# A change to a kernel

A Trainium2 kernel in raw Bass. Each change is traced through the code before it is run; then its result is given, and at the end why.

## The inputs

From the reference program:

~~~python
kernel_name = 'mk_cond_seq_d2_seqx_r4_5a59b3'
~~~

The reference program's inputs, by name, type and shape:

~~~text
x: float32 [16, 256, 256]
cond_1024: float32 [16, 256]
fside_BxSxS_0: float32 [16, 256, 256]
mask_BxS_bk0: bool [16, 256]
L0_cond_sigmas: float32 [8, 1]
L0_cond_center_shift: float32 [8, 1]
L0_cond_gamma: float32 [256]
L0_cond_beta: float32 [256]
L1_cond_attn_norm_w: float32 [256]
L1_cond_qkv_w: float32 [768, 256]
L1_cond_qkv_b: float32 [768]
L1_cond_out_w: float32 [256, 256]
L1_cond_out_b: float32 [256]
L1_cond_film_w: float32 [512, 256]
L1_cond_film_b: float32 [512]
L1_cond_sq_norm_w: float32 [256]
L1_cond_s_norm_w: float32 [256]
L1_cond_mha_in_w: float32 [768, 256]
L1_cond_mha_in_b: float32 [768]
L1_cond_mha_out_w: float32 [256, 256]
L1_cond_mha_out_b: float32 [256]
L1_cond_gate_w: float32 [256, 512]
L1_cond_gate_b: float32 [256]
L1_cond_ffn_norm_w: float32 [256]
L1_cond_gu_w: float32 [2048, 256]
L1_cond_gu_b: float32 [2048]
L1_cond_down_w: float32 [256, 1024]
L1_cond_down_b: float32 [256]
~~~

## The kernel

This version passes the check below. Parts that the changes do not touch are left out, as marked.

~~~python
import math
from contextlib import ExitStack
import numpy as np
import concourse.bass as bass
from concourse import mybir
F32 = mybir.dt.float32
U8 = mybir.dt.uint8
ALU = mybir.AluOpType
ACT = mybir.ActivationFunctionType
AX = mybir.AxisListType
P = 128
B = 16
L = 256
C = 256
KN = 8
TAPS = 15
NT = 2
# ... lines 18 to 22 left out
NPAIR = KN // 2
# ... lines 24 to 28 left out
def shape_tables():
# ... lines 30 to 50 left out
    out = {"t_F": F, "t_FT": F.T, "t_W": W, "t_taps": taps, "t_avg": avg, "t_eye": np.eye(P),
           "t_cos": rope(c16), "t_sin": rope(s16)}
    return {n: np.ascontiguousarray(a.astype(np.float32)) for n, a in out.items()}
def tiles(v):
    return v.rearrange("(t p) n -> p t n", p=P)
def at(b, per, n):
    return b * per + n
def build(nc, d, out):
    with ExitStack() as ctx:
        psum = ctx.enter_context(nc.psum_tensor("bank", [P, 8 * 512], F32))
        ps = [psum[:, 512 * i:512 * (i + 1)] for i in range(8)]
        def sb(name, shape, dt=F32):
# ... lines 63 to 69 stand in the diff
        QR = sb("QR", [P, NT, B])
        qg = sb("qg", [P, NT, B])
        RG = sb("RG", [P, L])
        BP = sb("BP", [P, L])
        filmG = sb("filmG", [P, NT, B])
        filmS = sb("filmS", [P, NT, B])
        keybias = sb("keybias", [P, NT, B])
        vrow = sb("vrow", [P, B])
        w_qkv = sb("w_qkv", [P, NT, 3 * L])
        w_out = sb("w_out", [P, NT, L])
        w_min = sb("w_min", [P, NT, 3 * L])
        w_mout = sb("w_mout", [P, NT, L])
        w_gate = sb("w_gate", [P, 4, L])
        w_gu = sb("w_gu", [P, NT, 2 * HID])
        w_down = sb("w_down", [P, MT, L])
# ... lines 85 to 93 left out
        n_s = sb("n_s", [P, NT])
        n_ffn = sb("n_ffn", [P, NT])
        mhalf = sb("mhalf", [P, NT])
        weights_in = sem("weights_in")
        layer1 = [(w_qkv[:], tiles(d["qkv_wT"])), (w_out[:], tiles(d["out_wT"])),
                  (w_min[:], tiles(d["mha_in_wT"])), (w_mout[:], tiles(d["mha_out_wT"])),
                  (w_gate[:], tiles(d["gate_wT"])), (w_gu[:], tiles(d["gu_wT"])),
                  (w_down[:], tiles(d["down_wT"])),
# ... lines 102 to 105 left out
                  (n_s[:], d["s_norm_w"]), (n_ffn[:], d["ffn_norm_w"])]
        with ExitStack() as first_ctx:
            def sb1(name, shape, dt=F32):
# ... lines 109 to 114 stand in the diff
            avg = sb1("avg", [P, P])
            q16 = sb1("q16", [B, L])
# ... lines 117 to 128 left out
            sT8 = sb1("sT8", [P, NT, KN, B])
# ... lines 130 to 143 left out
            half = sb1("half", [P, P + 1])
            mf = sb1("mf", [B, C])
# ... lines 146 to 152 stand in the diff
            tables_in = sem1("tables_in")
            x_in = [sem1(f"x_in{i}") for i in range(2)]
            xT_ps, xT_sb, blur_in = sem1("xT_ps"), sem1("xT_sb"), sem1("blur_in")
            D_ps, D_sb = sem1("D_ps"), sem1("D_sb")
            consts = sem1("consts")
            q_ps, q_sb, qr_ps, qr_sb = sem1("q_ps"), sem1("q_sb"), sem1("qr_ps"), sem1("qr_sb")
            film_ps, film_th = sem1("film_ps"), sem1("film_th")
            mask_ok, maskT_ps, maskT_sb = sem1("mask_ok"), sem1("maskT_ps"), sem1("maskT_sb")
            q8_sb, s_sb, sb_ps = sem1("q8_sb"), sem1("s_sb"), sem1("sb_ps")
            step = sem1("step")
            gz_ok, ge_ok = sem1("gz_ok"), sem1("ge_ok")
            blur_ok, blurT_ps, blurT_sb = sem1("blur_ok"), sem1("blurT_ps"), sem1("blurT_sb")
            V_ps, at0_ok, mean_ps = sem1("V_ps"), sem1("at0_ok"), sem1("mean_ps")
# ... lines 166 to 173 stand in the diff
                     (avg[:], d["t_avg"]), (m8[:], d["mask"]),
                     (gamma[:], d["gamma"]), (beta[:], d["beta"]),
                     (n_attn[:], d["attn_norm_w"]), (filmW[:], tiles(d["film_wT"])),
# ... lines 177 to 180 left out
            def _(sp):
                for dst, src in small[0::2]:
                    sp.dma_start(dst, src).then_inc(tables_in, 16)
                for s in range(2):
                    sp.dma_start(xb[:, s], tiles(d["x"][s])).then_inc(x_in[s], 16)
                with sp.Fori(0, B // 2 - 1) as two:
# ... lines 187 to 192 stand in the diff
                    pool.dma_start(sig[i * B:(i + 1) * B, :],
                                   d["sigmas"][i].partition_broadcast(B)).then_inc(blur_in, 16)
# ... lines 195 to 204 left out
            def _(act):
# ... lines 206 to 209 left out
                for ft in range(NT):
                    nc.scalar.activation(film[:, 0, ft, :], ps[6][:, ft * B:(ft + 1) * B], ACT.Tanh,
                                         bias=filmB[:, ft:ft + 1]).then_inc(film_th, 1)
                for ft in range(NT):
                    a = nc.scalar.activation(filmS[:, ft, :], ps[6][:, (2 + ft) * B:(3 + ft) * B], ACT.Identity,
                                             bias=filmB[:, 2 + ft:3 + ft])
                a.then_inc(film_th, 1)
                act.wait_ge(gz_ok, 1)
                nc.scalar.activation(g[:], g[:], ACT.Exp, scale=-0.5, accum_out=gs[:, 3:4]).then_inc(ge_ok, 1)
                with act.Fori(0, B // 2) as two:
                    for s in range(2):
                        act.wait_ge(xT_ps, two * 2 + s + 1)
                        for lt in range(NT):
                            nc.scalar.activation(xT[:, bass.ds(two * 2 + s, 1), lt, :], ps[s][:, lt * C:(lt + 1) * C], ACT.Copy,
                                                 accum_out=csum[:, lt, bass.ds(two * 2 + s, 1)]).then_inc(xT_sb, 1)
# ... lines 225 to 227 left out
                nc.scalar.activation(w[:], w[:], ACT.Tanh, scale=0.05).then_inc(th_ok, 1)
                with act.Fori(0, B) as b:
# ... lines 230 to 242 stand in the diff
                for lt in range(NT):
                    m = nc.tensor.transpose(ps[7][:, lt * B:(lt + 1) * B], q16[:, lt * P:(lt + 1) * P], eye[0:B, 0:B])
                m.then_inc(q_ps, 1)
                pe.wait_ge(mask_ok, 1)
                for t in range(NT):
                    m = nc.tensor.transpose(ps[5][:, t * B:(t + 1) * B], mf[:, t * P:(t + 1) * P], eye[0:B, 0:B])
                m = nc.tensor.matmul(ps[5][:, 2 * B:3 * B], allpad[:, 1:2].broadcast_to([B, P]), eye[0:B, 0:B],
# ... lines 250 to 252 left out
                for mt in range(4):
                    for kt in range(NT):
                        m = nc.tensor.matmul(ps[6][:, mt * B:(mt + 1) * B], filmW[:, kt, mt * P:(mt + 1) * P],
                                             qT[:, kt, :], start=(kt == 0), stop=(kt == 1))
# ... lines 257 to 277 left out
                def spectrum_x(s, batch):
                    pe.wait_ge(xT_sb, batch * 2 + 6)
                    pe.wait_ge(D_sb, batch + 1)
# ... lines 281 to 316 left out
                with pe.Fori(0, B) as b:
                    for pr in range(NPAIR):
                        pe.wait_ge(E_ok, at(b, NPAIR, pr + 1))
                        for lt in range(NT):
                            pe.wait_ge(abs_ok, at(b, 8, 2 * pr + lt + 1))
# ... lines 322 to 324 left out
                            m.then_inc(y_ps, 1)
                pe.wait_ge(bn_ok, 2)
                for n in range(2):
                    for lt in range(NT):
                        m = nc.tensor.matmul(ps[4 + n][:, lt * P:(lt + 1) * P],
                                             st[:, 5 + n, lt:lt + 1].broadcast_to([P, P]), eye[:],
# ... lines 331 to 333 left out
            def _(dve):
# ... lines 335 to 338 left out
                    dve.wait_ge(step, n[0])
                dve.sem_inc(D_sb, 2)
# ... lines 341 to 347 stand in the diff
                link(nc.vector.tensor_scalar(allpad[:, 1:2], allpad[:, 0:1], -1.0, 1.0, ALU.mult, ALU.add))
                nc.vector.tensor_scalar(mf[:], mf[:], allpad[:, 1:2], NEG, ALU.mult, ALU.mult).then_inc(mask_ok, 1)
# ... lines 350 to 355 left out
                nc.vector.tensor_copy(QR[:], ps[4][:, 0:2 * B]).then_inc(qr_sb, 1)
                dve.wait_ge(film_th, 3)
                link(nc.vector.tensor_scalar(film[:, 1], film[:, 0], 0.1, 1.0, ALU.mult, ALU.add))
# ... lines 359 to 361 left out
                for lt in range(NT):
                    v = nc.vector.tensor_copy(qT8[:, lt], qT[:, lt, :].unsqueeze(1).broadcast_to([P, KN, B]))
                v.then_inc(q8_sb, 1)
                dve.wait_ge(blur_in, 16 * 2 * KN)
# ... lines 366 to 442 left out
                nc.vector.tensor_copy(wT[:, 0], ps[3][:, 0:P]).then_inc(wT_sb, 1)
                nc.vector.tensor_copy(wT[:, 1], ps[3][:, P:2 * P]).then_inc(wT_sb, 1)
# ... lines 445 to 447 left out
                def spectrum(b, pr, batch):
                    dve.wait_ge(y_ps, at(b, 8, 2 * pr + 2))
                    for kt in range(NT):
                        for j in range(2):
                            e = nc.vector.tensor_scalar(
                                E[:, pr % 2, kt, j, :], D[:, bass.ds(batch, 1), kt, :],
                                wT[:, kt, 2 * pr + j, bass.ds(batch, 1)], QR[:, kt, bass.ds(batch, 1)],
                                ALU.mult, ALU.add)
                    e.then_inc(E_ok, 1)
                def turn(b, last=False):
                    for pr in range(NPAIR):
                        if pr < NPAIR - 1:
                            spectrum(b, pr + 1, b)
# ... lines 461 to 467 stand in the diff
                                in1=xT[:, bass.ds(b, 1), lt, :].broadcast_to([P, 2, C]),
                                op0=ALU.mult, op1=ALU.add,
                                accum_out=sums[:, lt, bass.ds(b * NPAIR + pr, 1)]).then_inc(o_ok, 1)
                spectrum(0, 0, 0)
# ... lines 472 to 478 stand in the diff
                nc.vector.tensor_scalar(st[:, 0, :], st[:, 0, :], 1.0 / N, None, ALU.mult)
                link(nc.vector.tensor_scalar(st[:, 1, :], st[:, 1, :], 1.0 / N, BN_EPS, ALU.mult, ALU.add))
# ... lines 481 to 487 left out
                for lt in range(NT):
                    nc.vector.tensor_scalar(qg[:, lt, :], qT[:, lt, :], st[:, 5, lt:lt + 1], None, ALU.mult)
# ... lines 490 to 495 left out
        with ExitStack() as second_ctx:
            def sb2(name, shape, dt=F32):
                return second_ctx.enter_context(nc.sbuf_tensor(name, shape, dt))
            def sem2(name):
# ... lines 500 to 508 stand in the diff
            qgs = sb2("qgs", [P, NT])
            QGB = sb2("QGB", [P, L])
            score = sb2("score", [P, NT, KN])
# ... lines 512 to 541 left out
            orec = sb2("orec", [P, 4, NT * 4])
            O = sb2("O", [P, NT, L])
# ... lines 544 to 552 stand in the diff
            poolstep = sem2("poolstep")
            ms_ok = [sem2(f"ms_ok{i}") for i in range(4)]
            mse_ok = [sem2(f"mse_ok{i}") for i in range(4)]
            rs_ok = [sem2(f"rs_ok{i}") for i in range(4)]
            kb_ok, mobv_ok, tok0b_ok, tok2b_ok = sem2("kb_ok"), sem2("mobv_ok"), sem2("tok0b_ok"), sem2("tok2b_ok")
            srcT_ps, srcT_ok, kv_ps, kv_ok = sem2("srcT_ps"), sem2("srcT_ok"), sem2("kv_ps"), sem2("kv_ok")
            X1_ok, X1T_ps, X1T_ok = sem2("X1_ok"), sem2("X1T_ps"), sem2("X1T_ok")
            qkv_ps, qk_ok, v_ok, rsin_ok, rcos_ok, qp_ok = (sem2(n) for n in
                ("qkv_ps", "qk_ok", "v_ok", "rsin_ok", "rcos_ok", "qp_ok"))
            QKT_ps, QKT_ok = sem2("QKT_ps"), sem2("QKT_ok")
            S_ps, max_ok, qmax_ps, qmax_ok, St_ps, Pt_ok, O_ps = (sem2(n) for n in
                ("S_ps", "max_ok", "qmax_ps", "qmax_ok", "St_ps", "Pt_ok", "O_ps"))
            Oh_ok, Og_ps, div_ok, O_ok = (sem2(n) for n in
                ("Oh_ok", "Og_ps", "div_ok", "O_ok"))
            OT_ps, OT_ok = sem2("OT_ps"), sem2("OT_ok")
            att_ps, tok1_ok, tok1T_ps, tok1T_ok = sem2("att_ps"), sem2("tok1_ok"), sem2("tok1T_ps"), sem2("tok1T_ok")
            X2T_ok, cq_ps, cq_ok = sem2("X2T_ok"), sem2("cq_ps"), sem2("cq_ok")
            upd_ps, upd_ok, updT_ps, updT_ok = sem2("upd_ps"), sem2("upd_ok"), sem2("updT_ps"), sem2("updT_ok")
            gate_ps, z_ok, zt_ok, tok2_ok = sem2("gate_ps"), sem2("z_ok"), sem2("zt_ok"), sem2("tok2_ok")
            X3_ok, X3T_ps, X3T_ok = sem2("X3_ok"), sem2("X3T_ps"), sem2("X3T_ok")
            gu_ps, act_ok, prod2_ok, hid_ok, down_ps, res_ok = (sem2(n) for n in
                ("gu_ps", "act_ok", "prod2_ok", "hid_ok", "down_ps", "res_ok"))
            clear_ok = sem2("clear_ok")
            NG = 8
            NW = 16
            FIRST_MIX_BANKS = (0, 1, 2, 3, 0, 1, 2, 3)
            MIX_BANKS = (5, 6, 7, 7, 7, 6, 7, 1)
            OUT_BANKS, QUERY_BANKS, MOUT_BANKS, GATE_BANKS = (2, 0), (2, 1), (2, 1), (3, 0)
            HEAD_BANKS = (4, 5, 6, 7)
            def after(b):
                return (b + 1) % B
            def turned(engine, t, e):
                def places(v, odd):
                    return v[:, t, :].rearrange("p (n e) -> p n e", e=2)[:, :, odd]
                return engine.tensor_tensor(places(QKr, e), places(QK, 1 - e), places(rope_sin, e), ALU.mult)
# ... lines 588 to 608 stand in the diff
                nc.gpsimd.memset(QP[:], 0.0).then_inc(poolstep, 1)
                for a in range(2):
# ... lines 611 to 613 left out
                nc.gpsimd.memset(QP[:, :, H:2 * H, MAX_COL:MAX_COL + 1], 1.0).then_inc(pads_ok, 1)
                nc.gpsimd.memset(QP[:, :, 0:H, ONE_COL:ONE_COL + 1], 1.0).then_inc(pads_ok, 1)
# ... lines 616 to 633 stand in the diff
                    nb = b + 1
                    pool.wait_ge(tok0_ok, b + 1)
                    nc.gpsimd.tensor_tensor(tok0b[:], tok0[:], b_out[:].unsqueeze(1).broadcast_to([P, NT, L]),
                                            ALU.add).then_inc(tok0b_ok, 1)
                    pool.wait_ge(rope_in, 32)
# ... lines 639 to 643 left out
                    for t in range(NT):
                        c = nc.gpsimd.tensor_copy(
# ... lines 646 to 663 stand in the diff
                    mean_to_rstd(nb, 1)
            @block.scalar
            def _(act):
                def squares_of(n, t, ready=None):
                    for tt in range(NT):
                        if ready:
# ... lines 670 to 686 stand in the diff
                        a_ = nc.scalar.activation(score[:, ct, :], score[:, ct, :], ACT.Exp, bias=smax[:, ct:ct + 1],
                                                  accum_out=ssum[:, ct:ct + 1])
                    a_.then_inc(sexp_ok, 1)
                def heads_T_out(b, a):
                    for g4 in range(4):
                        act.wait_ge(QKT_ps, at(b, 8, 4 * a + g4 + 1))
                        nc.scalar.activation(QKT[:, g4, :], ps[HEAD_BANKS[g4]][:], ACT.Copy).then_inc(QKT_ok, 1)
                def maxima_out(b, a, g):
                    act.wait_ge(qmax_ps, at(b, NG, 4 * a + g + 1))
                    nc.scalar.activation(QKT[:, g, 0:C], ps[4][:, 0:C], ACT.Copy).then_inc(qmax_ok, 1)
                def exponents(b, a, g, pair):
                    act.wait_ge(St_ps, at(b, NW, 8 * a + 2 * g + pair + 1))
                    if g >= 2 and pair == 0:
                        act.wait_ge(O_ps, at(b, NG, 4 * a + g - 1))
                    nc.scalar.activation(Pt[:, g % 2, 2 * pair:2 * pair + 2].rearrange("p j t c -> p (j t c)"),
                                         psum[:, 4 * 512:6 * 512], ACT.Exp).then_inc(Pt_ok, 1)
                def values_out(b, a, g):
                    act.wait_ge(O_ps, at(b, NG, 4 * a + g + 1))
                    nc.scalar.activation(Oh[:, g % 2], ps[6][:, 0:C], ACT.Copy).then_inc(Oh_ok, 1)
                def attention(b, a, early, between):
# ... lines 707 to 711 left out
                    for g in range(1, 4):
                        early(g)
                        maxima_out(b, a, g)
                        values_out(b, a, g - 1)
                        exponents(b, a, g, 0)
# ... lines 717 to 748 stand in the diff
                            for ft in range(NT):
                                s_ = nc.scalar.activation(srcT[:, ft, :], ps[7][:, ft * C:(ft + 1) * C], ACT.Copy,
                                                          scale=n_s[:, ft:ft + 1])
                            s_.then_inc(srcT_ok, 1)
# ... lines 753 to 762 stand in the diff
                    act.wait_ge(tok1T_ps, b + 1)
                    for ft in range(NT):
                        a_ = nc.scalar.activation(XT[:, ft, :], ps[5][:, ft * C:(ft + 1) * C], ACT.Copy,
# ... lines 766 to 780 stand in the diff
                    act.wait_ge(updT_ps, b + 1)
                    nc.scalar.activation(updT[:], ps[5][:], ACT.Copy).then_inc(updT_ok, 1)
# ... lines 783 to 789 stand in the diff
                                             scale=n_ffn[:, ft:ft + 1]).then_inc(X3T_ok, 1)
                    for m in range(MT):
# ... lines 792 to 794 left out
                        nc.scalar.activation(th[:, m % 2, :], ps[m % 4][:, 0:C], ACT.Tanh, scale=0.5,
                                             bias=b_guh[:, m:m + 1])
                        nc.scalar.activation(val[:, m % 2, :], ps[m % 4][:, C:2 * C], ACT.Identity, scale=0.5,
# ... lines 798 to 805 stand in the diff
            @block.tensor
            def _(pe):
                def turn(bank, t, done, ready=None):
                    for tt in range(NT):
                        if ready:
                            pe.wait_ge(ready[0], at(ready[1], NT, tt + 1))
                        for ft in range(NT):
                            m = nc.tensor.transpose(ps[bank][:, ft * C + tt * P:ft * C + (tt + 1) * P],
                                                    t[:, tt, ft * P:(ft + 1) * P], eye[:])
                    m.then_inc(done, 1)
                def project(bank, col, tt, xT, wt, lo, n):
                    for kt in range(NT):
                        m = nc.tensor.matmul(ps[bank][:, col:col + n], xT[:, kt, tt * P:(tt + 1) * P],
                                             wt[:, kt, lo:lo + n], start=(kt == 0), stop=(kt == NT - 1))
                    return m
                def gain_rows(m):
                    pe.wait_ge(qgs_ok, m + 1)
                    for lt in range(NT):
# ... lines 824 to 838 stand in the diff
                            for tt in range(NT):
                                h0 = part * H + 4 * g4
                                m = nc.tensor.transpose(
                                    ps[HEAD_BANKS[g4]][:, part * C + tt * P:part * C + (tt + 1) * P],
                                    QP[:, tt, h0:h0 + 4, :].rearrange("p h e -> p (h e)"), eye[:])
# ... lines 844 to 873 left out
                def values(b, a, g):
# ... lines 875 to 890 left out
                def attention(b, a, fill):
# ... lines 892 to 898 left out
                    for g in range(1, 4):
                        if g < 3:
                            scores(b, a, g + 1)
                        else:
                            fill("last maxima")
                        turn_maxima(b, a, g)
                        values(b, a, g - 1)
                        scores_T(b, a, g, 0)
                        turn_values(b, a, g - 1)
                        fill("pair", g)
                        scores_T(b, a, g, 1)
                    fill("last exponents")
                    values(b, a, 3)
                    fill("last values")
                    turn_values(b, a, 3)
# ... lines 914 to 934 stand in the diff
                    pe.wait_ge(v_ok, at(b, 2, 2))
                    turn_heads(b, 0)
# ... lines 937 to 984 stand in the diff
                    pe.wait_ge(OT_ok, at(b, 2, 2))
# ... lines 986 to 992 stand in the diff
                                pe.wait_ge(updT_ok, b + 1)
                            xT_ = tok1T if kt < 2 else updT
# ... lines 995 to 1003 stand in the diff
                                pe.wait_ge(hid_ok, at(b, MT, m_ - 3))
                            for part in range(2):
                                for kt in range(NT):
                                    if m_ == 0 and part == 0:
                                        pe.wait_ge(X3T_ok, at(b, NT, kt + 1))
                                    c0 = part * HID + m_ * P
                                    m = nc.tensor.matmul(ps[m_ % 4][:, part * C:(part + 1) * C],
                                                         w_gu[:, kt, c0:c0 + P], XT[:, kt, :],
                                                         start=(kt == 0), stop=(kt == 1))
# ... lines 1013 to 1021 left out
            def _(dve):
                def gain(m, batch):
                    nc.vector.tensor_copy(qgs[:], qg[:, :, bass.ds(batch, 1)]).then_inc(qgs_ok, 1)
# ... lines 1025 to 1027 left out
                def scores_of(m, i):
                    dve.wait_ge(o2_ok, at(m, KN, i + 1))
                    if i == 0:
                        dve.wait_ge(QGB_ok, m + 1)
                    for ct in range(NT):
                        if i >= 1:
                            dve.wait_ge(dot_ok, at(m, NT * KN, NT * (i - 1) + ct + 1))
                        nc.vector.tensor_tensor_reduce(dead[:, ct], o2[:, i, ct, :], QGB[:], 1.0, 0.0, ALU.mult,
                                                       ALU.add, score[:, ct, i:i + 1]).then_inc(dot_ok, 1)
                def scores_max(m):
                    dve.wait_ge(dot_ok, at(m, NT * KN, NT * KN))
                    nc.vector.tensor_reduce(smax[:], score[:], AX.X, ALU.max, negate=True).then_inc(score_ok, 1)
                def weigh(m, i):
# ... lines 1041 to 1043 left out
                    for ct in range(NT):
# ... lines 1045 to 1047 left out
                        else:
                            dve.wait_ge(wsum_ok, at(m, 19, NT * i + ct))
                            nc.vector.scalar_tensor_tensor(out=tok0[:, ct, :], in0=o2[:, i, ct, :],
                                                           scalar=score[:, ct, i:i + 1], in1=tok0[:, ct, :],
                                                           op0=ALU.mult, op1=ALU.add).then_inc(wsum_ok, 1)
                def normalise(m):
                    for ct in range(NT):
                        dve.wait_ge(wsum_ok, at(m, 19, 16 + ct))
# ... lines 1056 to 1059 left out
                    nc.vector.tensor_tensor(tok0[:], tok0[:], BP[:].unsqueeze(1).broadcast_to([P, NT, L]),
                                            ALU.add).then_inc(tok0_ok, 1)
# ... lines 1062 to 1068 left out
                def kv_out(b, tt):
# ... lines 1070 to 1073 left out
                    nc.vector.scalar_tensor_tensor(
                        out=heads(VP[1][:, tt, 0:H * VW], VW)[:, :, 0:HD], in0=heads(ps[tt][:, L:2 * L]),
                        scalar=rstd[:, 0, tt:tt + 1], in1=heads(b_min[:, 2 * L:3 * L]),
                        op0=ALU.mult, op1=ALU.add).then_inc(kv_ok, 1)
# ... lines 1078 to 1104 left out
                dve.sem_inc(out_done, 16)
                dve.sem_inc(res_ok, 1)
# ... lines 1107 to 1116 left out
                dve.wait_ge(rope_in, 32)
                with dve.Fori(0, B) as b:
                    nb = b + 1
                    gain(nb, after(b))
                    nc.vector.tensor_scalar(mobv[:], b_mout[:], vrow[:, bass.ds(b, 1)], None, ALU.mult).then_inc(mobv_ok, 1)
                    for tt in range(NT):
                        dve.wait_ge(qkv_ps, at(b, 4, 2 * tt + 1))
                        nc.vector.tensor_tensor(QK[:, tt, :], ps[2 * tt][:], b_qkv[:, 0:2 * L], ALU.add).then_inc(qk_ok, 1)
# ... lines 1125 to 1129 left out
                        nc.vector.tensor_tensor(heads(VP[0][:, tt, 0:H * VW], VW)[:, :, 0:HD],
                                                heads(ps[2 * tt + 1][:, 0:L]), heads(b_qkv[:, 2 * L:3 * L]),
                                                ALU.add).then_inc(v_ok, 1)
                    for tt in range(NT):
                        dve.wait_ge(rcos_ok, at(b, 2, tt + 1))
                        dve.wait_ge(rsin_ok, at(b, 2, tt + 1))
                        nc.vector.tensor_tensor(QP[:, tt, :, 0:HD], heads(QKc[:, tt, :]), heads(QKr[:, tt, :]),
                                                ALU.add).then_inc(qp_ok, 1)
# ... lines 1138 to 1148 left out
                    for tt in range(NT):
                        dve.wait_ge(att_ps, at(b, 2, tt + 1))
                        nc.vector.tensor_tensor(tok1[:, tt, :], ps[OUT_BANKS[tt]][:, 0:L], tok0b[:, tt, :],
                                                ALU.add).then_inc(tok1_ok, 1)
# ... lines 1153 to 1155 left out
                    for tt in range(NT):
                        dve.wait_ge(cq_ps, at(b, 2, tt + 1))
                        nc.vector.scalar_tensor_tensor(
                            out=QP[:, tt, 0:H, 0:HD], in0=heads(ps[QUERY_BANKS[tt]][:, 0:L]),
                            scalar=rq[:, tt:tt + 1], in1=heads(b_min[:, 0:L]), op0=ALU.mult,
                            op1=ALU.add).then_inc(cq_ok, 1)
# ... lines 1162 to 1166 left out
                    for tt in range(NT):
                        dve.wait_ge(upd_ps, at(b, 2, tt + 1))
                        nc.vector.scalar_tensor_tensor(out=upd[:, tt, :], in0=ps[MOUT_BANKS[tt]][:, 0:L],
                                                       scalar=vrow[:, bass.ds(b, 1)], in1=mobv[:],
                                                       op0=ALU.mult, op1=ALU.add).then_inc(upd_ok, 1)
                    scores_of(nb, 6)
                    for tt in range(NT):
                        dve.wait_ge(gate_ps, at(b, 2, tt + 1))
                        nc.vector.tensor_tensor(z[:, tt, :], ps[GATE_BANKS[tt]][:, 0:L], b_gate[:],
                                                ALU.add).then_inc(z_ok, 1)
                        dve.wait_ge(zt_ok, at(b, 2, tt + 1))
                        nc.vector.scalar_tensor_tensor(out=z[:, tt, :], in0=z[:, tt, :], scalar=1.0, in1=upd[:, tt, :],
                                                       op0=ALU.add, op1=ALU.mult).then_inc(step2, 1)
                        dve.wait_ge(step2, at(b, 3, 2 + tt))
                        nc.vector.scalar_tensor_tensor(out=tok2[:, tt, :], in0=z[:, tt, :], scalar=0.5,
                                                       in1=tok1[:, tt, :], op0=ALU.mult, op1=ALU.add).then_inc(tok2_ok, 1)
                        dve.wait_ge(tok2_ok, at(b, 2, tt + 1))
                        nc.vector.tensor_tensor_reduce(X[:, tt, :], tok2[:, tt, :], tok2[:, tt, :], 1.0 / L, RMS_EPS,
                                                       ALU.mult, ALU.add, mse[:, 3, tt:tt + 1]).then_inc(mse_ok[3], 1)
# ... lines 1186 to 1191 left out
                    for m in range(MT):
                        dve.wait_ge(act_ok, at(b, MT, m + 1))
                        nc.vector.scalar_tensor_tensor(out=th[:, m % 2, :], in0=th[:, m % 2, :], scalar=1.0,
                                                       in1=val[:, m % 2, :], op0=ALU.add, op1=ALU.mult).then_inc(prod2_ok, 1)
                        dve.wait_ge(prod2_ok, at(b, MT, m + 1))
                        nc.vector.scalar_tensor_tensor(out=hid[:, m, :], in0=ps[m % 4][:, 0:C], scalar=b_gu[:, m:m + 1],
                                                       in1=th[:, m % 2, :], op0=ALU.add, op1=ALU.mult).then_inc(hid_ok, 1)
# ... lines 1199 to 1206 left out
                    dve.wait_ge(out_done, at(b, 16, 16))
# ... lines 1208 to 1240 left out
~~~

## The check

Each version is built for the chip and then run in the instruction-level simulator with its race detector on. The run must end, and the outputs must be finite and agree with the reference within bounds. A version can fail by a data race, a semaphore race, a deadlock, NaN or inf, wrong values, a read of memory that it has not written, or a refusal by the build. The simulator fills memory that was never written with NaN and refuses most reads of bytes that still belong to an earlier tile. The race detector takes semaphore waits and drains, with what follows from them, as order. Queue order serves between TensorE's matmuls and transposes, except in the row-tile case below; on another engine it does not order a compute instruction's write after an earlier compute instruction's read, whatever the distance. It also counts as data races, when nothing orders them, two engines on one PSUM bank and 32-partition quadrant, reads included; two matmuls from different row tiles of one tiling mode into one bank and quadrant; and two Pool instructions in which different Q7 cores both read or both write the same 16 partitions, the cores being counted from each operand's start partition. A wait on an engine's compute instruction covers its earlier compute instructions. Most reads of SBUF or PSUM bytes last written under another tensor's name are refused, padding included.

## Change 1, to the kernel above

~~~diff
--- before.py
+++ after.py
@@ -63,7 +63,7 @@
             return ctx.enter_context(nc.sbuf_tensor(name, shape, dt))
         def sem(name):
             return ctx.enter_context(nc.semaphore(name))
-        D = sb("D", [P, B, NT, C])
+        stored = nc.dram_tensor("stored", (B, 2 * NPAIR, P, 2 * C), F32).ap()
         Fm = sb("Fm", [P, NT, L])
         eye = sb("eye", [P, P])
         wT = sb("wT", [P, NT, KN, B])
@@ -109,6 +109,7 @@
                 return first_ctx.enter_context(nc.sbuf_tensor(name, shape, dt))
             def sem1(name):
                 return first_ctx.enter_context(nc.semaphore(name))
+            D = sb1("D", [P, B, NT, C])
             FT = sb1("FT", [P, NT, L])
             Wt = sb1("Wt", [P, NT, L])
             taps = sb1("taps", [P, TAPS])
@@ -146,7 +147,8 @@
             allpad = sb1("allpad", [B, 2])
             film = sb1("film", [P, 2, NT, B])
             E = sb1("E", [P, 2, NT, 2, C])
-            o = sb1("o", [P, 4, 2, C])
+            o = sb1("o", [P, 2 * NPAIR, 2, C])
+            squared = sb1("squared", [P, 2, 2, C])
             sums = sb1("sums", [P, NT, B * NPAIR])
             squares = sb1("squares", [P, NT, B * NPAIR])
             st = sb1("st", [P, 8, NT])
@@ -166,8 +168,8 @@
             prod_ok, root_ok, th_ok = sem1("prod_ok"), sem1("root_ok"), sem1("th_ok")
             w_ok, wT_ps, wT_sb = sem1("w_ok"), sem1("wT_ps"), sem1("wT_sb")
             E_ok = sem1("E_ok")
-            y_ps, o_ok = sem1("y_ps"), sem1("o_ok")
-            abs_ok, o_free = sem1("abs_ok"), sem1("o_free")
+            y_ps, o_ok, o_out = sem1("y_ps"), sem1("o_ok"), sem1("o_out")
+            abs_ok, sq_ok = sem1("abs_ok"), sem1("sq_ok")
             var_ok, rstd_ok, bn_ok, bn_ps = sem1("var_ok"), sem1("rstd_ok"), sem1("bn_ok"), sem1("bn_ps")
             small = [(q16[:], d["cond"]), (eye[:], d["t_eye"]), (FT[:], tiles(d["t_FT"])),
                      (Fm[:], tiles(d["t_F"])), (Wt[:], tiles(d["t_W"])), (taps[:], d["t_taps"]),
@@ -187,6 +189,11 @@
                     for s in range(2):
                         sp.wait_ge(xT_ps, two * 2 + s + 1)
                         sp.dma_start(xb[:, s], tiles(d["x"][two * 2 + (s + 2)])).then_inc(x_in[s], 16)
+                with sp.Fori(0, B) as b:
+                    for n in range(2 * NPAIR):
+                        sp.wait_ge(o_ok, at(b, 8, n + 1))
+                        sp.dma_start(stored[b, n], o[:, n].rearrange("p j c -> p (j c)")).then_inc(o_out, 16)
+                sp.wait_ge(o_out, 16 * 8 * (B + 1))
             @block.gpsimd
             def _(pool):
                 for i in range(KN):
@@ -230,13 +237,14 @@
                     for n in range(2 * NPAIR + 1):
                         if n < 2 * NPAIR:
                             act.wait_ge(y_ps, at(b, 8, n + 1) + 4)
-                            act.wait_ge(o_free, at(b, 8, n + 1))
-                            nc.scalar.activation(o[:, n % 4], ps[n % 4][:], ACT.Abs).then_inc(abs_ok, 1)
+                            act.wait_ge(o_out, at(b, 8 * 16, 16 * (n + 1)))
+                            nc.scalar.activation(o[:, n], ps[n % 4].rearrange("p (j c) -> p j c", j=2),
+                                                 ACT.Abs).then_inc(abs_ok, 1)
                         if n >= 1:
                             act.wait_ge(o_ok, at(b, 8, n))
                             nc.scalar.activation(
-                                o[:, (n - 1) % 4], o[:, (n - 1) % 4], ACT.Square,
-                                accum_out=squares[:, (n - 1) % 2, bass.ds(b * NPAIR + (n - 1) // 2, 1)]).then_inc(o_free, 1)
+                                squared[:, n % 2], o[:, n - 1], ACT.Square,
+                                accum_out=squares[:, (n - 1) % 2, bass.ds(b * NPAIR + (n - 1) // 2, 1)]).then_inc(sq_ok, 1)
             @block.tensor
             def _(pe):
                 pe.wait_ge(tables_in, ALL_TABLES)
@@ -341,7 +349,7 @@
                 dve.sem_inc(xT_sb, 4)
                 dve.sem_inc(y_ps, 4)
                 dve.sem_inc(abs_ok, 4)
-                dve.sem_inc(o_free, 4)
+                dve.sem_inc(o_out, 16 * 8)
                 dve.wait_ge(tables_in, ALL_TABLES)
                 link(nc.vector.tensor_copy(mf[:], m8[:]))
                 link(nc.vector.tensor_reduce(allpad[:, 0:1], mf[:], AX.X, ALU.min))
@@ -461,7 +469,7 @@
                         elif not last:
                             spectrum(b + 1, 0, b + 1)
                         for lt in range(NT):
-                            slot = 2 * (pr % 2) + lt
+                            slot = 2 * pr + lt
                             dve.wait_ge(abs_ok, at(b, 8, 2 * pr + lt + 1) + 4)
                             nc.vector.scalar_tensor_tensor(
                                 out=o[:, slot], in0=o[:, slot], scalar=1.0,
@@ -472,7 +480,7 @@
                 with dve.Fori(0, B - 1) as b:
                     turn(b)
                 turn(B - 1, last=True)
-                dve.wait_ge(o_free, 4 + 8 * B)
+                dve.wait_ge(sq_ok, 8 * B)
                 N = float(B * C * KN)
                 nc.vector.tensor_reduce(st[:, 0, :], sums[:], AX.X, ALU.add)
                 link(nc.vector.tensor_reduce(st[:, 1, :], squares[:], AX.X, ALU.add))
@@ -500,9 +508,8 @@
                 return second_ctx.enter_context(nc.semaphore(name))
             rope_cos = sb2("rope_cos", [P, NT, 2 * L])
             rope_sin = sb2("rope_sin", [P, NT, 2 * L])
-            x2 = sb2("x2", [P, NT, L])
             src = sb2("src", [P, NT, L])
-            E2 = sb2("E2", [P, 4, NT, C])
+            oT = sb2("oT", [P, NPAIR, NT, 2, C])
             o2 = sb2("o2", [P, KN, NT, L])
             dead = sb2("dead", [P, NT, L])
             deadA = sb2("deadA", [P, NT, L])
@@ -544,9 +551,10 @@
             OT = sb2("OT", [P, NT, C])
             th = sb2("th", [P, 2, C])
             val = sb2("val", [P, 2, C])
-            rope_in, x2_in, src_in, out_done = sem2("rope_in"), sem2("x2_in"), sem2("src_in"), sem2("out_done")
+            rope_in, src_in, out_done = sem2("rope_in"), sem2("src_in"), sem2("out_done")
+            oT_in = [sem2(f"oT_in{i}") for i in range(NPAIR)]
             pads_ok, qgs_ok, QGB_ps, QGB_ok = sem2("pads_ok"), sem2("qgs_ok"), sem2("QGB_ps"), sem2("QGB_ok")
-            E2_ok, y2_ps, abs2_ok, o2_ok = sem2("E2_ok"), sem2("y2_ps"), sem2("abs2_ok"), sem2("o2_ok")
+            y2_ps, o2_ok = sem2("y2_ps"), sem2("o2_ok")
             dot_ok, score_ok, sexp_ok = sem2("dot_ok"), sem2("score_ok"), sem2("sexp_ok")
             wsum_ok, tok0_ok = sem2("wsum_ok"), sem2("tok0_ok")
             step2 = sem2("step2")
@@ -588,21 +596,31 @@
             block = second_ctx.enter_context(nc.Block())
             @block.sync
             def _(sp):
-                sp.dma_start(x2[:], tiles(d["x"][0])).then_inc(x2_in, 16)
+                def load_o(batch, pr):
+                    sp.dma_start(oT[:, pr].rearrange("p t j c -> p t (j c)"),
+                                 stored[batch, 2 * pr:2 * pr + 2].rearrange("t p n -> p t n")).then_inc(oT_in[pr], 16)
+                for pr in range(NPAIR):
+                    load_o(0, pr)
                 sp.dma_start(src[:], tiles(d["fside"][0])).then_inc(src_in, 16)
                 sp.dma_start(rope_cos[:], tiles(d["t_cos"])).then_inc(rope_in, 16)
                 sp.dma_start(rope_sin[:], tiles(d["t_sin"])).then_inc(rope_in, 16)
-                sp.wait_ge(o2_ok, KN)
-                sp.dma_start(x2[:], tiles(d["x"][1])).then_inc(x2_in, 16)
+                for pr in range(NPAIR):
+                    sp.wait_ge(y2_ps, 2 * pr + 2)
+                    load_o(1, pr)
                 with sp.Fori(0, B) as b:
+                    for pr in range(2):
+                        sp.wait_ge(y2_ps, at(b + 1, KN, 2 * pr + 2))
+                        load_o(after(b + 1), pr)
                     sp.wait_ge(kv_ok, at(b, 2, 2))
                     sp.dma_start(src[:], tiles(d["fside"][after(b)])).then_inc(src_in, 16)
-                    sp.wait_ge(o2_ok, at(b + 1, KN, KN))
-                    sp.dma_start(x2[:], tiles(d["x"][after(b + 1)])).then_inc(x2_in, 16)
+                    for pr in range(2, NPAIR):
+                        sp.wait_ge(y2_ps, at(b + 1, KN, 2 * pr + 2))
+                        load_o(after(b + 1), pr)
                     sp.wait_ge(res_ok, b + 2)
                     sp.dma_start(tiles(out[b]), res[:]).then_inc(out_done, 16)
                 sp.wait_ge(src_in, 16 * (B + 1))
-                sp.wait_ge(x2_in, 16 * (B + 2))
+                for pr in range(NPAIR):
+                    sp.wait_ge(oT_in[pr], 16 * (B + 2))
                 sp.wait_ge(out_done, 16 * B + 16)
             @block.gpsimd
             def _(pool):
@@ -616,18 +634,11 @@
                 for a in range(2):
                     ones_v = VP[a][:, :, 0:H * VW].rearrange("p t (h e) -> p t h e", e=VW)[:, :, :, ONE_COL:VW]
                     nc.gpsimd.memset(ones_v, 1.0).then_inc(pads_ok, 1)
-                def add_x(m, i):
-                    if i == 0:
-                        pool.wait_ge(x2_in, at(m, 16, 16))
-                    pool.wait_ge(abs2_ok, at(m, KN, i + 1))
-                    nc.gpsimd.tensor_tensor(o2[:, i], o2[:, i], x2[:], ALU.add).then_inc(o2_ok, 1)
                 def mean_to_rstd(m, n):
                     pool.wait_ge(ms_ok[n], at(m, 2, 2))
                     nc.gpsimd.tensor_tensor(mse[:, n], ms[:, n], rms_eps[:], ALU.add).then_inc(mse_ok[n], 1)
                     pool.wait_ge(mse_ok[n], m + 1)
                     nc.gpsimd.tensor_tensor(rstd[:, n], mse[:, n], mhalf[:], ALU.pow).then_inc(rs_ok[n], 1)
-                for i in range(KN):
-                    add_x(0, i)
                 pool.wait_ge(pads_ok, 5)
                 mean_to_rstd(0, 1)
                 with pool.Fori(0, B) as b:
@@ -646,18 +657,12 @@
                             QP[:, t, H:2 * H, ONE_COL:ONE_COL + 1],
                             keybias[:, t, bass.ds(b, 1)].unsqueeze(1).broadcast_to([P, H, 1]))
                     c.then_inc(kb_ok, 1)
-                    for i in range(3):
-                        add_x(nb, i)
                     mean_to_rstd(b, 0)
-                    add_x(nb, 3)
                     mean_to_rstd(b, 2)
-                    for i in range(4, 7):
-                        add_x(nb, i)
                     for tt in range(NT):
                         pool.wait_ge(mse_ok[3], at(b, 2, tt + 1))
                         nc.gpsimd.tensor_tensor(rstd[:, 3, tt:tt + 1], mse[:, 3, tt:tt + 1], mhalf[:, tt:tt + 1],
                                                 ALU.pow).then_inc(rs_ok[3], 1)
-                    add_x(nb, 7)
                     pool.wait_ge(tok2_ok, at(b, 2, 2))
                     nc.gpsimd.tensor_tensor(tok2b[:], tok2[:], b_down[:].unsqueeze(1).broadcast_to([P, NT, L]),
                                             ALU.add).then_inc(tok2b_ok, 1)
@@ -670,17 +675,10 @@
                             act.wait_ge(ready[0], at(ready[1], NT, tt + 1))
                         nc.scalar.activation(deadA[:, tt], t[:, tt, :], ACT.Square, scale=L ** -0.5,
                                              accum_out=ms[:, n, tt:tt + 1]).then_inc(ms_ok[n], 1)
-                def spectrum(m, batch, i, first=False):
-                    if not first:
-                        act.wait_ge(y2_ps, at(m, KN, i - 3))
-                    for kt in range(NT):
-                        e = nc.scalar.activation(E2[:, i % 4, kt, :], D[:, bass.ds(batch, 1), kt, :], ACT.Identity,
-                                                 scale=wT[:, kt, i, bass.ds(batch, 1)],
-                                                 bias=QR[:, kt, bass.ds(batch, 1)])
-                    e.then_inc(E2_ok, 1)
-                def abs_y(m, i, bank):
+                def o_out_of(m, i, bank):
                     act.wait_ge(y2_ps, at(m, KN, i + 1))
-                    nc.scalar.activation(o2[:, i], ps[bank][:], ACT.Abs).then_inc(abs2_ok, 1)
+                    nc.scalar.activation(o2[:, i], ps[bank].rearrange("p (t l) -> p t l", t=NT),
+                                         ACT.Copy).then_inc(o2_ok, 1)
                 def softmax_kernels(m):
                     act.wait_ge(score_ok, m + 1)
                     for ct in range(NT):
@@ -717,32 +715,26 @@
                         between(g)
                         exponents(b, a, g, 1)
                     values_out(b, a, 3)
-                for i in range(-4, KN):
-                    if i >= 0:
-                        abs_y(0, i, FIRST_MIX_BANKS[i])
-                    if 0 <= i + 4 < KN:
-                        spectrum(0, 0, i + 4, first=(i < 0))
-                for i in range(4):
-                    spectrum(1, 1, i)
+                for i in range(KN):
+                    o_out_of(0, i, FIRST_MIX_BANKS[i])
                 softmax_kernels(0)
                 act.wait_ge(tok0_ok, 1)
                 squares_of(1, tok0)
                 with act.Fori(0, B) as b:
-                    nb, nxt, nxt2 = b + 1, after(b), after(b + 1)
+                    nb = b + 1
                     act.wait_ge(X1T_ps, b + 1)
                     for ft in range(NT):
                         a_ = nc.scalar.activation(XT[:, ft, :], ps[4][:, ft * C:(ft + 1) * C], ACT.Identity,
                                                   scale=filmG[:, ft, bass.ds(b, 1)], bias=filmS[:, ft, bass.ds(b, 1)])
                     a_.then_inc(X1T_ok, 1)
                     for i in range(2):
-                        abs_y(nb, i, MIX_BANKS[i])
+                        o_out_of(nb, i, MIX_BANKS[i])
                     heads_T_out(b, 0)
                     def self_early(g):
                         if g == 0:
-                            spectrum(nb, nxt, 4)
-                            abs_y(nb, 2, MIX_BANKS[2])
+                            o_out_of(nb, 2, MIX_BANKS[2])
                         if g == 3:
-                            abs_y(nb, 3, MIX_BANKS[3])
+                            o_out_of(nb, 3, MIX_BANKS[3])
                     def self_between(g):
                         if g == 0:
                             act.wait_ge(srcT_ps, b + 1)
@@ -753,10 +745,8 @@
                         if g == 1:
                             act.wait_ge(src_in, at(b, 16, 16))
                             squares_of(0, src)
-                        if g in (2, 3):
-                            spectrum(nb, nxt, g + 3)
                     attention(b, 0, self_early, self_between)
-                    abs_y(nb, 4, MIX_BANKS[4])
+                    o_out_of(nb, 4, MIX_BANKS[4])
                     act.wait_ge(OT_ps, at(b, 2, 1))
                     nc.scalar.activation(OT[:], ps[4], ACT.Copy).then_inc(OT_ok, 1)
                     squares_of(2, tok1, ready=(tok1_ok, b))
@@ -766,15 +756,13 @@
                                                   scale=n_sq[:, ft:ft + 1])
                     a_.then_inc(X2T_ok, 1)
                     nc.scalar.activation(tok1T[:], ps[5][:], ACT.Copy).then_inc(tok1T_ok, 1)
-                    abs_y(nb, 5, MIX_BANKS[5])
+                    o_out_of(nb, 5, MIX_BANKS[5])
                     heads_T_out(b, 1)
                     def cross_early(g):
                         if g == 0:
-                            spectrum(nb, nxt, 7)
-                            abs_y(nb, 6, MIX_BANKS[6])
+                            o_out_of(nb, 6, MIX_BANKS[6])
                     def cross_between(g):
-                        if g in (1, 2):
-                            spectrum(b + 2, nxt2, g - 1)
+                        pass
                     attention(b, 1, cross_early, cross_between)
                     act.wait_ge(OT_ps, at(b, 2, 2))
                     nc.scalar.activation(OT[:], ps[4], ACT.Copy).then_inc(OT_ok, 1)
@@ -783,7 +771,7 @@
                     for tt in range(NT):
                         act.wait_ge(z_ok, at(b, 2, tt + 1))
                         nc.scalar.activation(z[:, tt, :], z[:, tt, :], ACT.Tanh, scale=0.5).then_inc(zt_ok, 1)
-                    abs_y(nb, 7, MIX_BANKS[7])
+                    o_out_of(nb, 7, MIX_BANKS[7])
                     act.wait_ge(X3T_ps, b + 1)
                     for ft in range(NT):
                         nc.scalar.activation(XT[:, ft, :], ps[7][:, ft * C:(ft + 1) * C], ACT.Copy,
@@ -798,8 +786,6 @@
                                              bias=b_guh[:, MT + m:MT + m + 1]).then_inc(act_ok, 1)
                         if m == 0:
                             softmax_kernels(nb)
-                        if m in (2, 4):
-                            spectrum(b + 2, nxt2, m // 2 + 1)
                         if m == 6:
                             act.wait_ge(tok0_ok, nb + 1)
                             squares_of(1, tok0)
@@ -824,15 +810,13 @@
                         i_ = nc.tensor.matmul(ps[4][:, lt * P:(lt + 1) * P], qgs[:, lt:lt + 1].broadcast_to([P, P]),
                                               eye[:], start=True, stop=True)
                     i_.then_inc(QGB_ps, 1)
-                def mix(m, i, bank, halves=(0, 1)):
-                    pe.wait_ge(E2_ok, at(m, KN, i + 1))
-                    for ct in halves:
-                        for kt in range(NT):
-                            i_ = nc.tensor.matmul(ps[bank][:, ct * L:(ct + 1) * L],
-                                                  E2[:, i % 4, kt, ct * P:(ct + 1) * P], Fm[:, kt, :],
-                                                  start=(kt == 0), stop=(kt == 1))
-                    if ct == 1:
-                        i_.then_inc(y2_ps, 1)
+                def turn_o(m, i, bank):
+                    pe.wait_ge(oT_in[i // 2], at(m, 16, 16))
+                    for ct in range(NT):
+                        for lt in range(NT):
+                            i_ = nc.tensor.transpose(ps[bank][:, ct * L + lt * P:ct * L + (lt + 1) * P],
+                                                     oT[:, i // 2, lt, i % 2, ct * P:(ct + 1) * P], eye[:])
+                    i_.then_inc(y2_ps, 1)
                 def turn_heads(b, a):
                     for g4 in range(4):
                         for part in range(2):
@@ -914,21 +898,21 @@
                 gain_rows(0)
                 for i in range(KN):
                     if i >= 4:
-                        pe.wait_ge(abs2_ok, i - 3)
-                    mix(0, i, FIRST_MIX_BANKS[i])
+                        pe.wait_ge(o2_ok, i - 3)
+                    turn_o(0, i, FIRST_MIX_BANKS[i])
                 with pe.Fori(0, B) as b:
                     nb = b + 1
                     pe.wait_ge(X1_ok, b + 1)
                     turn(4, X, X1T_ps)
-                    mix(nb, 0, MIX_BANKS[0])
+                    turn_o(nb, 0, MIX_BANKS[0])
                     pe.wait_ge(X1T_ok, b + 1)
                     for tt in range(NT):
                         project(2 * tt, 0, tt, XT, w_qkv, 0, 2 * L).then_inc(qkv_ps, 1)
                         project(2 * tt + 1, 0, tt, XT, w_qkv, 2 * L, L).then_inc(qkv_ps, 1)
                     gain_rows(nb)
                     pe.wait_ge(res_ok, b + 1)
-                    mix(nb, 1, MIX_BANKS[1])
-                    pe.wait_ge(abs2_ok, at(nb, KN, 2))
+                    turn_o(nb, 1, MIX_BANKS[1])
+                    pe.wait_ge(o2_ok, at(nb, KN, 2))
                     pe.wait_ge(QGB_ok, nb + 1)
                     pe.wait_ge(qp_ok, at(b, 2, 2))
                     pe.wait_ge(kb_ok, b + 1)
@@ -937,48 +921,43 @@
                     def self_fill(where, g=None):
                         if where == "first maxima":
                             pe.wait_ge(QKT_ok, at(b, NG, 4))
-                            mix(nb, 2, MIX_BANKS[2])
+                            turn_o(nb, 2, MIX_BANKS[2])
                         if (where, g) == ("pair", 0):
-                            pe.wait_ge(abs2_ok, at(nb, KN, 3))
+                            pe.wait_ge(o2_ok, at(nb, KN, 3))
                             pe.wait_ge(src_in, at(b, 16, 16))
                             turn(7, src, srcT_ps)
                         if (where, g) == ("pair", 1):
                             pe.wait_ge(srcT_ok, b + 1)
-                            mix(nb, 3, MIX_BANKS[3], halves=(0,))
-                        if (where, g) == ("pair", 2):
-                            mix(nb, 3, MIX_BANKS[3], halves=(1,))
+                            turn_o(nb, 3, MIX_BANKS[3])
                         if where == "last maxima":
                             pe.wait_ge(max_ok, at(b, NG, 4))
                             project(0, 0, 0, srcT, w_min, L, 2 * L).then_inc(kv_ps, 1)
                         if (where, g) == ("pair", 3):
-                            pe.wait_ge(abs2_ok, at(nb, KN, 4))
-                            mix(nb, 4, MIX_BANKS[4], halves=(0,))
+                            pe.wait_ge(o2_ok, at(nb, KN, 4))
+                            turn_o(nb, 4, MIX_BANKS[4])
                         if where == "last exponents":
                             project(1, 0, 1, srcT, w_min, L, 2 * L).then_inc(kv_ps, 1)
-                        if where == "last values":
-                            mix(nb, 4, MIX_BANKS[4], halves=(1,))
                     attention(b, 0, self_fill)
                     pe.wait_ge(O_ok, at(b, NG, 4))
                     turn(4, O, OT_ps)
-                    mix(nb, 5, MIX_BANKS[5], halves=(0,))
+                    turn_o(nb, 5, MIX_BANKS[5])
                     pe.wait_ge(OT_ok, at(b, 2, 1))
                     pe.wait_ge(kv_ok, at(b, 2, 1))
                     for tt in range(NT):
                         project(OUT_BANKS[tt], 0, tt, OT, w_out, 0, L).then_inc(att_ps, 1)
                     turn(5, tok1, tok1T_ps, ready=(tok1_ok, b))
-                    mix(nb, 5, MIX_BANKS[5], halves=(1,))
                     pe.wait_ge(X2T_ok, b + 1)
                     pe.wait_ge(kv_ok, at(b, 2, 2))
                     for tt in range(NT):
                         project(QUERY_BANKS[tt], 0, tt, XT, w_min, 0, L).then_inc(cq_ps, 1)
                     pe.wait_ge(cq_ok, at(b, 2, 2))
-                    pe.wait_ge(abs2_ok, at(nb, KN, 6))
+                    pe.wait_ge(o2_ok, at(nb, KN, 6))
                     pe.wait_ge(tok1T_ok, b + 1)
                     turn_heads(b, 1)
                     def cross_fill(where, g=None):
                         if where == "first maxima":
                             pe.wait_ge(QKT_ok, at(b, NG, 8))
-                            mix(nb, 6, MIX_BANKS[6])
+                            turn_o(nb, 6, MIX_BANKS[6])
                     attention(b, 1, cross_fill)
                     pe.wait_ge(O_ok, at(b, NG, 8))
                     turn(4, O, OT_ps)
@@ -986,7 +965,7 @@
                     for tt in range(NT):
                         project(MOUT_BANKS[tt], 0, tt, OT, w_mout, 0, L).then_inc(upd_ps, 1)
                     turn(5, upd, updT_ps, ready=(upd_ok, b))
-                    pe.wait_ge(abs2_ok, at(nb, KN, 7))
+                    pe.wait_ge(o2_ok, at(nb, KN, 7))
                     for tt in range(NT):
                         for kt in range(4):
                             if (tt, kt) == (0, 2):
@@ -995,9 +974,9 @@
                             m = nc.tensor.matmul(ps[GATE_BANKS[tt]][:, 0:L], xT_[:, kt % 2, tt * P:(tt + 1) * P],
                                                  w_gate[:, kt, :], start=(kt == 0), stop=(kt == 3))
                         m.then_inc(gate_ps, 1)
-                    mix(nb, 7, MIX_BANKS[7])
+                    turn_o(nb, 7, MIX_BANKS[7])
                     turn(7, X, X3T_ps, ready=(X3_ok, b))
-                    pe.wait_ge(abs2_ok, at(nb, KN, 8))
+                    pe.wait_ge(o2_ok, at(nb, KN, 8))
                     for m_ in range(MT + 2):
                         if m_ < MT:
                             if m_ >= 4:
~~~

### Trace

1. Hunks in order.
- D moves from the shared context to the first one; DRAM tensor `stored` (16, 8, 128, 512) is added.
- `o` grows from 4 to 8 slots and `squared` (2 slots) is added; `o_free` becomes `o_out` (DMA) and `sq_ok` (ACT).
- SP gains a first-block loop that stores `o[:, n]`, incrementing `o_out` by 16.
- ACT Abs waits on `o_out`; Square writes `squared`.
- DVE pre-increments `o_out` by 128, uses slot `2 * pr + lt`, and finally waits on `sq_ok`.
- Second block: `x2`, `E2`, `E2_ok`, `abs2_ok` and `x2_in` go; `oT` and four `oT_in` come. SP reloads `oT`.
- Pool loses `add_x`; ACT loses `spectrum`, and `abs_y` becomes a Copy incrementing `o2_ok`; PE `mix` becomes `turn_o`, without split halves.

2. Space. D is 16·2·256·4 = 32 KiB in either context. The first block grows by 8 KiB for `o` and 4 KiB for `squared`, 12 KiB in all. The second loses 32 + 2 + 8 KiB and gains 16 KiB for `oT`. The first total cannot be formed because many allocations are left out; nothing printed shows an overflow.

3. Contents of `o`. y for slot n sits in bank n % 4 as (j c), 512 fp32. Abs writes `o[:, n]`, DVE adds `xT` at slot `2 * pr + lt`, and Square reads `o[:, n - 1]` after `o_ok` ≥ 8b + n. The store waits `o_ok` ≥ 8b + n + 1, the DVE result of that slot. Square no longer overwrites `o`, so the stored bytes are the unsquared sum. Both ACT and the DMA only read at that point. Values are right.

4. Is an old Square's read ordered before the next Abs into its slot? Square of slot 0 runs in trip n = 1, and Abs of slot 2 follows it. DVE waits that `abs_ok`, then increments `o_ok` for slot 2, which ACT waits on in trip n = 3. Slot 7's Square at n = 8 precedes Abs(b + 1, 0), whose `o_ok` ACT waits on at n = 1. Both precede the reuse of those slots. The ACT side closes through DVE; `squared` is only written and never consumed.

5. Is the DMA's read of `o[:, n]` ordered before Abs(b + 1, n)? The lines are `act.wait_ge(o_out, at(b, 8 * 16, 16 * (n + 1)))` and `sp.dma_start(stored[b, n], ...).then_inc(o_out, 16)`. DVE adds 128 at the start.
For b = 0, n = 0..7 the thresholds are 16..128, all met by the preload. For b = 1, n = 0 the threshold is 144: preload plus one full DMA, meant to be store (0, 0). For b = 1, n = 7 it is 256; for b = 15, n = 0 it is 1936.

6. Which stores may be in flight at that threshold of 144? ACT has already passed `o_ok` ≥ 8 in trip n = 8 of b = 0. SP needs only `o_ok` ≥ 1..8 for stores (0, 0)..(0, 7) and never waits for a store before issuing the next; its sole wait on `o_out` is after the loop, at 16·8·17 = 2176. All eight may be outstanding on one semaphore.
The Trainium skill's page "DMA: Bandwidth & Descriptors" says completion is not FIFO per issuing engine, and that two DMAs in flight sharing one semaphore let a wait be met by the later one's engine increments. So 144 can be reached by a mixture of partial increments from several stores, while (0, 0) still reads slot 0. Abs(1, 0) may then overwrite it.

7. Could another wait restore the order? Before Abs(1, 0), ACT waits on `y_ps` and `o_ok`; those come from PE and DVE, neither of which waits on `o_out` in the printed code. Nothing else identifies store (0, 0). The same holds at each n below 7: at n = 3 in b = 1 the threshold is 192, four stores, while eight may be in flight. At n = 7 the threshold 256 does need all of (0, 0)..(0, 7), unless a store of b = 1 has been issued, which `o_ok` ≥ 9 allows by then. The wait can therefore be met by different increments: a semaphore race, with an unordered write over the DMA's source behind it.

8. Other shared DMA semaphores. `tables_in`, `blur_in` and `rope_in` are waited on for totals in the printed lines. Each `x_in[s]` has its own buffer. `oT_in[pr]` has one load in flight: load (1, pr) follows `y2_ps` ≥ 2pr + 2, and that turn waited for load (0, pr). In the loop, load m = b + 2 follows `y2_ps` ≥ 8(b + 1) + 2pr + 2, after PE read m = b + 1. The reuse of `oT` is ordered.

9. DRAM order. SP waits for `o_out` ≥ 2176, preload 128 plus all 128 stores of 16, before leaving the first block; SP itself issues the loads in the second. `stored` is fully written before being read. Batch is m mod 16: 0, 1, then `after(b + 1)`; the last loads are unused but drained at 16·18.

10. Deadlock. SP in trip b waits for turns 1 and 3 of nb, then `kv_ok`, then turns 5 and 7, then `res_ok`. PE does turn 3 in "pair" 1, before the key/value projections, and turns 5 and 7 before the hidden layer. Turn 3's `srcT` needs the src load of the previous trip, already issued. PE's `o2_ok` waits at 2, 3, 4, 6, 7 and 8 match ACT's copies. No cycle appears.

11. Banks and operands. `turn_o` writes four 128-column transposes of fp32 into one bank, at the places where `mix` started its halves. Turn 4 in bank 7 waits `o2_ok` of turn 3. Output columns ct·L + lt·P with in partition l and column c give o2 as [c, l], which the copy splits as (t l). Legal for PE and ACT.

12. Removed Pool work. `mean_to_rstd(b, 0)` still waits on `ms_ok[0]`, which follows the src load gated by `kv_ok`; `tok2b` still waits `tok2_ok`. `o2[:, i]` is rewritten by ACT only after ACT waited `tok0_ok` for the preceding m. These close.

13. Weighing. Step 6 is the only fault found, and it is met in the first block at b = 1, n = 0. It is a possible order rather than a certain one, and an in-order simulation would still compute right numbers. The forecast is that the race detector reports `o_out`'s intermediate wait as a semaphore race, with a data-race report on `o` as the nearest alternative.

Verdict before the run: it fails with a semaphore race (chance of passing: 21 in 100).

### Result

The version failed with a semaphore race.

~~~text
SemaphoreRace: Activation (I-300) waits for semaphore $140 o_out >= 144, which can be met by SP (I-102) (incremented it to 144) and also by SP (I-158) (incremented it to 256): on hardware the wait may pass after either.
~~~

## Trying a fix

Steps 6 and 7 found it: Activation's `o_out` >= 144 can be met by SP's I-102 (to 144) or I-158 (to 256), eight stores sharing one count. Each slot of `o` needs its own semaphore, preload and drain; waiting on totals would undo the eight-slot overlap.

~~~diff
--- before.py
+++ after.py
@@ -169,5 +169,6 @@
             w_ok, wT_ps, wT_sb = sem1("w_ok"), sem1("wT_ps"), sem1("wT_sb")
             E_ok = sem1("E_ok")
-            y_ps, o_ok, o_out = sem1("y_ps"), sem1("o_ok"), sem1("o_out")
+            y_ps, o_ok = sem1("y_ps"), sem1("o_ok")
+            o_out = [sem1(f"o_out{n}") for n in range(2 * NPAIR)]
             abs_ok, sq_ok = sem1("abs_ok"), sem1("sq_ok")
             var_ok, rstd_ok, bn_ok, bn_ps = sem1("var_ok"), sem1("rstd_ok"), sem1("bn_ok"), sem1("bn_ps")
@@ -193,6 +194,7 @@
                     for n in range(2 * NPAIR):
                         sp.wait_ge(o_ok, at(b, 8, n + 1))
-                        sp.dma_start(stored[b, n], o[:, n].rearrange("p j c -> p (j c)")).then_inc(o_out, 16)
-                sp.wait_ge(o_out, 16 * 8 * (B + 1))
+                        sp.dma_start(stored[b, n], o[:, n].rearrange("p j c -> p (j c)")).then_inc(o_out[n], 16)
+                for n in range(2 * NPAIR):
+                    sp.wait_ge(o_out[n], 16 * (B + 1))
             @block.gpsimd
             def _(pool):
@@ -238,5 +240,5 @@
                         if n < 2 * NPAIR:
                             act.wait_ge(y_ps, at(b, 8, n + 1) + 4)
-                            act.wait_ge(o_out, at(b, 8 * 16, 16 * (n + 1)))
+                            act.wait_ge(o_out[n], at(b, 16, 16))
                             nc.scalar.activation(o[:, n], ps[n % 4].rearrange("p (j c) -> p j c", j=2),
                                                  ACT.Abs).then_inc(abs_ok, 1)
@@ -350,5 +352,6 @@
                 dve.sem_inc(y_ps, 4)
                 dve.sem_inc(abs_ok, 4)
-                dve.sem_inc(o_out, 16 * 8)
+                for slot_out in o_out:
+                    dve.sem_inc(slot_out, 16)
                 dve.wait_ge(tables_in, ALL_TABLES)
                 link(nc.vector.tensor_copy(mf[:], m8[:]))
~~~

For slot n the wait in batch b needs 16 from DVE plus b whole stores. Store (b, n) follows Abs(b, n) through `abs_ok` and `o_ok`, so no later store can fill the count, and each final total is 272. Seven more semaphores are taken in the first block, whose total is partly hidden. The larger risk is a second fault in the rearranged second block, where the removed `add_x` and `spectrum` waits once gave order; the printed waits appear to cover it. Chance of passing: 77 in 100.

The patched version passed the check.

The pass confirms that one semaphore per slot removes the reported race. The patch cures the fault and was not run on a chip. All eight stores of a trip may still be in flight; the price is seven more semaphores. No second fault showed in the rearranged second block, which answers the forecast's larger risk for this check. No run tested the declaration, wait, preload and drain hunks apart.

## Why change 1 failed

The deciding rule is the check's: an increment that a wait does not count, but that could help meet it in place of one that it counts, must be ordered after the wait, or after the increments that the wait counts. At `o_out` >= 144 the wait counts store (0, 0), and the increments of stores (0, 1) to (0, 7) are ordered after neither. The Trainium skill's page "DMA: Bandwidth & Descriptors" gives the ground in hardware, as step 6 tells. Before the change no DMA read `o`; its slots were released through `o_free` by Activation's own Squares, one engine counting in its own order. The result on a chip could be wrong: Abs may overwrite `o[:, 0]` while a store reads it (not run).

The trace in hindsight. The forecast before the first run was right. Steps 6 and 7 decided it, and both hold: the thresholds come out the same when recounted. Step 2 left the space total open because allocations are left out; the build of the patched version settles that it fits. That version keeps the `oT` loads, the DRAM order, the turns and the removed Pool work of steps 8 to 12, so for the check those are settled too. The data race on `o` that step 7 expected behind the semaphore race was not reported separately; the per-slot waits remove its ground.

To carry over. When a change stores several slots by DMA and waits for one slot's store before reusing it, count how many stores can be in flight on that semaphore; an intermediate count names a particular store only where every increment that it does not count is ordered after the wait or after the increments that it does count. One semaphore per slot, with the slot's next store ordered after the wait, gives that; so does a storing engine that waits for each store before it issues the next.
